# A change to a kernel

A Trainium2 kernel in raw Bass. Each change is traced through the code before it is run; then its result is given, and at the end why.

## The inputs

The reference program's inputs, by name, type and shape:

~~~text
L0_attn_x: float32 [2, 4096, 512]
L0_attn_Wq: float32 [512, 512]
L0_attn_Wk: float32 [512, 512]
L0_attn_Wv: float32 [512, 512]
L0_attn_Wa: float32 [512, 16]
L0_attn_ba: float32 [16]
L0_attn_Wb: float32 [512, 16]
L0_attn_bb: float32 [16]
L0_attn_Wg: float32 [512, 512]
L0_attn_Wo: float32 [512, 512]
L0_attn_g_norm: float32 [512]
L0_ffn_slot_init: float32 [64, 512]
L0_ffn_slot_scale: float32 [64, 1]
L0_ffn_w1: float32 [256, 1024]
L0_ffn_b1: float32 [256]
L0_ffn_w2: float32 [64, 256]
L0_ffn_b2: float32 [64]
L0_ffn_gru_wih: float32 [1536, 512]
L0_ffn_gru_whh: float32 [1536, 512]
L0_ffn_gru_bih: float32 [1536]
L0_ffn_gru_bhh: float32 [1536]
L0_ffn_wv: float32 [512, 512]
L0_ffn_bv: float32 [512]
L0_ffn_wo: float32 [512, 512]
L0_ffn_bo: float32 [512]
L0_ffn_tau: float32 [1]
~~~

## The kernel

This version passes the check below. Parts that the changes do not touch are left out, as marked.

~~~python
import numpy as np
import concourse.bass as bass
from concourse import mybir
from concourse.alu_op_type import AluOpType as ALU
from contextlib import ExitStack
f32 = mybir.dt.float32
i32 = mybir.dt.int32
ACT = mybir.ActivationFunctionType
AX = mybir.AxisListType
B, T, D = 2, 4096, 512
H, HD = 16, 32
NS, HID = 64, 256
P = 128
KC = D // P
NT = T // P
CH = 32
NC = P // CH
BIG = -3.0e38
def build(nc, x, Wq, Wk, Wv, Wa, ba, Wb, bb, Wg, Wo, g_norm, slot_init, slot_scale, w1, b1, w2, b2,
          wih, whh, bih, bhh, wv, bv, wo, bo, tau, out):
    ctx = ExitStack()
    with ctx:
# ... lines 23 to 36 left out
        WK = 4 * D + 2 * H
        W_K, W_Q, W_G, W_AB, W_V = 0, D, 2 * D, 3 * D, 3 * D + 2 * H
# ... lines 39 to 48 left out
        before = sb("before", P)
        upto = sb("upto", P)
        after = sb("after", P)
# ... lines 52 to 78 left out
        dm = [sb(f"dm{b}", H * (HD + 1)) for b in range(B)]
        E = [sb(f"E{b}", D) for b in range(B)]
        uw = [sb(f"uw{b}", 2 * D) for b in range(B)]
# ... lines 82 to 85 left out
        pk = [sb(f"pk{b}", 2 * D) for b in range(B)]
# ... lines 87 to 96 left out
        glx = sb("glx", NC * B * H)
# ... lines 98 to 100 left out
        def bc(col):
            return col.unsqueeze(2).to_broadcast([P, H, HD])
        def allheads(mask):
            return mask.unsqueeze(1).to_broadcast([P, H, HD])
        SMALL = {}
        at = 0
        for name, n in [("stats", 6), ("mv", 2), ("vs", 1), ("rstd", 1), ("nm", 1), ("nmr", 1),
# ... lines 108 to 110 left out
            SMALL[name] = (at, n)
            at += n
# ... lines 113 to 147 left out
        T = {name: sem2(name) for name in "gram_ps uw_ps nn pt qg uw ql".split()}
# ... lines 149 to 152 left out
        gq_turn, y1_turn = sem2("gq_turn"), sem2("y1_turn")
# ... lines 154 to 176 left out
        y_at = [banks(3, 2), banks(6, 2)]
# ... lines 178 to 182 left out
        gq_at = [[banks(6, 1), banks(5, 1)], [banks(2, 1), banks(5, 1)]]
# ... lines 184 to 218 left out
        wih_region = [(kqT[0], 2), (kqT[1], 2), (qg[0], 2), (qg[1], 2), (uw[0], 2), (uw[1], 2)]
# ... lines 220 to 241 left out
        wvn = [pk[k // 2][:, (k % 2) * D:(k % 2 + 1) * D] for k in range(KC)]
# ... lines 243 to 259 left out
        x2_mid = whole(kqT[0]) + whole(kqT[1]) + whole(qg[0]) + whole(qg[1]) + whole(uw[0]) + whole(uw[1])
# ... lines 261 to 263 left out
        at_all = [vk[0][:, 0:2 * D], vk[1][:, 0:2 * D], pk[0], pk[1]]
# ... lines 265 to 270 left out
        def mid(e, m):
            o_pe, o_act, o_dve = 9 * m, 8 * m, 9 * m
            if e is nc.tensor:
                mm, tr = nc.tensor.matmul, nc.tensor.transpose
                def turn(h):
# ... lines 276 to 278 left out
                def gate_product(dst, j, c, n):
                    for k in range(KC):
                        if j == 0 and k % 2 == 0:
                            e.wait_ge(mid_act, o_act + 1 + k // 2)
                        last = mm(dst, giT[:, k * P:(k + 1) * P], wihT_at(k, j)[:, c:c + n], start=(k == 0), stop=(k == KC - 1))
                    last.then_inc(mid_pe, 1)
                def value(k):
                    return mm(Bk[1][:, :], hTT[:, k * P:(k + 1) * P], voT_at(k), start=(k == 0), stop=(k == KC - 1))
                e.wait_ge(mid_dve, o_dve + 1)
                turn(0)
                e.wait_ge(mid_dve, o_dve + 2)
                turn(1)
# ... lines 291 to 298 left out
                turn(0)
# ... lines 300 to 302 left out
                turn(1)
# ... lines 304 to 324 left out
        def _(sp):
# ... lines 326 to 342 left out
            def load_rest(part):
                if part == 0:
                    for e in range(2):
                        load(pk[e][:, :].rearrange("p (k n) -> p k n", k=2),
# ... lines 347 to 359 left out
            def load_weights():
                wk = w_all[:, :].rearrange("p (k n) -> p k n", k=KC)
                for at, n, w in ((W_K, D, Wk), (W_V, D, Wv), (W_Q, D, Wq), (W_G, D, Wg), (W_AB, H, Wa), (W_AB + H, H, Wb)):
                    loadw(wk[:, :, at:at + n], w.rearrange("(k p) n -> p k n", p=P))
# ... lines 364 to 410 left out
            def since(sem_, value):
                if not isinstance(value, int) or value > 0:
                    sp.wait_ge(sem_, value)
# ... lines 414 to 466 left out
            def drain_loads():
                for b in range(B):
                    sp.wait_ge(y1_turn[b], 2 * NC * NT)
                for g in range(3):
                    at_load(g)
                for b in range(B):
                    sp.wait_ge(ch_ps[b], NC * NT)
# ... lines 474 to 629 left out
        def _(pe):
            mm, tr = nc.tensor.matmul, nc.tensor.transpose
# ... lines 632 to 650 left out
            def gh_part(r):
                pe.wait_ge(wt_ev, HSJ + 2 + r)
                for k in range(KC):
                    last = mm(gh_at, hsT[:, k * P:(k + 1) * P], whh_ring[r % 2][:, k * P:(k + 1) * P],
                              start=(k == 0), stop=(k == KC - 1))
                last.then_inc(gh_ps, 1)
            def value_part(k):
# ... lines 658 to 662 left out
                for e in range(KC):
                    last = mm(vo_at, wvn[e][:, k * P:(k + 1) * P], woT_at(e), start=(e == 0), stop=(e == KC - 1))
                last.then_inc(vo_ps, 1)
            def value_bias():
                pe.wait_ge(set_dve, 2)
                pe.wait_ge(vo_ev, KC)
                for e in range(KC):
                    last = mm(vo_at, bvx[:, e * P:(e + 1) * P], woT_at(e), start=(e == 0), stop=(e == KC - 1))
# ... lines 671 to 685 left out
            def route_hidden(n):
                for b in range(B):
                    pe.wait_ge(S["rxnT"], both(n, b))
                    for j2 in range(2):
                        for k in range(KC):
                            last = mm(ST[b][:, j2 * P:(j2 + 1) * P], w1T[:, k * HID + j2 * P:k * HID + (j2 + 1) * P],
                                      xnT[b][:, k * P:(k + 1) * P], start=(k == 0), stop=(k == KC - 1))
                    last.then_inc(S["h_ps"], 1)
            def route_logits(n):
                for b in range(B):
# ... lines 696 to 698 left out
                    for j2 in range(2):
                        last = mm(lgr_at[b], hT[b][:, j2 * P:(j2 + 1) * P], w2T[:, j2 * NS:(j2 + 1) * NS],
                                  start=(j2 == 0), stop=(j2 == 1))
                    last.then_inc(S["lg_ps"], 1)
            def route_slots(n):
                for b in range(B):
                    pe.wait_ge(S["al"], both(n, b))
                    mm(A[0][b * NS:(b + 1) * NS, :], alpha[:, b * NS:(b + 1) * NS], rx[n % 4][b][:, :],
                       start=(n == 1), stop=True, skip_group_check=True).then_inc(sl_ps, 1)
# ... lines 708 to 714 left out
            mm(A[0][:, :], aT_in[0:NS, :], hs[0:NS, :], start=True, stop=True).then_inc(set_pe, 1)
# ... lines 716 to 740 left out
            mm(Bk[1][:, 0:1], sums[:, :], ones[:, 0:1], start=True, stop=True).then_inc(last_sums, 1)
            mid(pe, 0)
            def q32(t, r, col, n):
                return t[CH * r:CH * (r + 1), col:col + n]
            def eight(t):
                return t.rearrange("p (h e) -> p h e", h=H // 2)
            def since(sem_, value):
                if not isinstance(value, int) or value > 0:
                    pe.wait_ge(sem_, value)
# ... lines 750 to 755 left out
            def ffn(n):
                pe.wait_ge(at_in, 16 * n)
                free((n - 2, (S["x2"], both(n - 2, 0))), (n - 1, (S["qn"], both(n - 1, 1))))
                free((n - 2, (T["uw"][1], nth(n - 2, 1))), (n - 1, (S["va"], both(n - 1, 1))))
                for b in range(B):
                    mm(ffn_at[b], aT_in[b * NS:(b + 1) * NS, :], sv[b * NS:(b + 1) * NS, :], start=True, stop=True)\
# ... lines 762 to 769 left out
            def project(b, at, n, dst, ks):
                for k in ks:
                    last = mm(dst, xnT[b][:, k * P:(k + 1) * P], w_all[:, k * WK + at:k * WK + at + n],
# ... lines 773 to 812 left out
            def proj_g(n, b, part):
# ... lines 814 to 819 left out
                for k in range(KC):
                    at = k * WK + W_G + part * P
                    last = mm(g_at[b][:, part * P:(part + 1) * P], w_all[:, at:at + P], xnT[b][:, k * P:(k + 1) * P],
# ... lines 823 to 825 left out
            def cum(n):
                pe.wait_ge(S["la"], n)
                free((n - 1, (T["uw"][1], nth(n - 1, 0))), (n, (S["kn"], both(n, 1))))
                for k, mask in enumerate((before, upto, after)):
                    mm(cum_at[:, 2 * k * H:2 * (k + 1) * H], mask[:, :], gla[:, :], start=(k == 0), stop=False, skip_group_check=True)
                for hq in range(NC):
                    last = mm(q32(cum_at, hq, 6 * H, 2 * H), ones[:, 0:HD], glx[:, hq * 2 * H:(hq + 1) * 2 * H],
                              start=False, stop=True, skip_group_check=True)
                last.then_inc(S["cum_ps"], 1)
            def dec(n, b):
# ... lines 836 to 840 left out
                mm(dec_at[b], after[:, :], dr[b][:, :], start=True, stop=True).then_inc(S["dec_ps"], 1)
            def gram(n, b, piece):
                part = piece // 2
                if piece == 0:
                    pe.wait_ge(S["kt"], both(n, b))
                    pe.wait_ge(S["qt"], both(n, b))
                    if b == 0:
                        free((n - 1, (T["uw"][0], nth(n - 1, 0))), (n, (S["kn"], both(n, 0))))
                    else:
                        free((n, (S["e4"], n)))
                if piece == 2:
                    if b == 0:
                        free((n - 2, (S["top"], both(n - 2 + NT, 1))), (n - 1, (T["qg"][0], nth(n - 1, 0))))
                    else:
                        free((n - 1, (S["ysq"], both(n - 1, 0))), (n, (S["va"], both(n, 0))))
                for h in range(piece * NC, (piece + 1) * NC):
                    at = (h - part * H // 2) * 2 * HD
                    for c in range(NC):
                        last = mm(q32(gram_at[b][part], c, at, 2 * HD), q32(kqT[b], c, h * 2 * HD, HD),
                                  q32(kqT[b], c, h * 2 * HD, 2 * HD), start=True, stop=True)
                if piece % 2 == 1:
                    last.then_inc(T["gram_ps"][b], 1)
            def apply_uw(n, b, piece):
                part = piece // 2
                if piece == 0:
                    pe.wait_ge(e_in[b], 16 * n)
                    pe.wait_ge(S["va"], both(n, b))
                    pe.wait_ge(S["vb"], both(n, b))
                    pe.wait_ge(S["kp"], both(n, b))
                    if b == 0:
                        free((n + 1, (S["kn"], both(n + 1, 0))), (n - 1, (S["yv"], both(n - 1, 1))))
                    else:
                        free((n + 1, (S["kn"], both(n + 1, 1))), (n - 1, (S["top"], both(n - 1 + NT, 0))))
                if piece == 2:
                    if b == 0:
                        free((n + 1, (S["va"], both(n + 1, 0))), (n - 1, (S["x2"], both(n - 1, 1))))
                    else:
                        free((n, (S["yv"], both(n, 0))))
                for h in range(piece * NC, (piece + 1) * NC):
                    at = (h - part * H // 2) * 2 * HD
                    for c in range(NC):
                        last = mm(q32(uw_at[b][part], c, at, 2 * HD), q32(E[b], c, h * HD, HD),
                                  vk3[b][CH * c:CH * (c + 1), n % 2::2 - n % 2, h, :], start=True, stop=True)
                if piece % 2 == 1:
                    last.then_inc(T["uw_ps"][b], 1)
            def qe_T(n, b, part):
                if part == 0:
                    pe.wait_ge(S["qe"], both(n, b))
                    if b == 0:
                        free((n - 1, (S["rxnT"], both(n - 1 + NT, 1))), (n, (T["pt"][0], nth(n, 1))))
                    else:
                        free((n + 1, (S["draw"], both(n + 1, 0))), (n, (S["gate"], both(n, 0))))
                else:
                    if b == 0:
                        free((n + 1, (S["xnT"], both(n + 1, 0))), (n - 1, (T["qg"][1], nth(n - 1, 1))))
                    else:
                        free((n + 1, (S["draw"], both(n + 1, 1))), (n, (T["qg"][0], nth(n, 1))))
                for k in range(2):
                    hb = 2 * part + k
# ... lines 900 to 907 stand in the diff
                    pe.wait_ge(S["kd"], both(n, b))
                    if part == 0:
                        if b == 0:
                            free((n, (T["uw"][0], nth(n, 1))))
                            free((n + 1, (S["va"], both(n + 1, 1))), (n - 1, (T["uw"][1], nth(n - 1, 1))))
                        else:
                            free((n + 1, (T["pt"][0], nth(n + 1, 1))), (n - 1, (S["top"], both(n - 1 + NT, 1))))
# ... lines 915 to 936 stand in the diff
                    pe.wait_ge(y1_turn[b], 2 * NC * n)
                since(scp[b], NC * (n - 1) + c)
                x = (c + 1) % 2
                for hb in range(KC):
                    for hq in range(NC):
                        at = (hb * NC + c) * 2 * HD
                        last = mm(q32(y_at[b], hq, at, 2 * HD), q32(st[b], hq, x * P + hb * HD, HD), q32(qg[b], hq, at, 2 * HD),
                                  start=False, stop=True, skip_group_check=True)
                last.then_inc(ch_ps[b], 1)
            def y_norm(n, b):
                pe.wait_ge(S["sqs"], both(n, b))
                if b == 0:
                    free((n, (S["ysq"], both(n, 0))))
                else:
                    free((n, (S["ysq"], both(n, 1))))
                mm(ones_at[b], sq[b][:, 0:P], ones[:, 0:1], start=True, stop=True).then_inc(S["ones_ps"], 1)
            def out_proj(n, b, part):
# ... lines 954 to 959 left out
                last = mm(wo_at[b], gate[b][:, part * P:(part + 1) * P], w_out[:, part * D:(part + 1) * D],
# ... lines 961 to 970 left out
            def hidden(n, b, part):
# ... lines 972 to 977 left out
                for k in range(KC):
                    last = mm(h_at[b][:, part * P:(part + 1) * P], w1T[:, k * HID + part * P:k * HID + (part + 1) * P],
# ... lines 980 to 982 left out
            def logits(n, b):
                pe.wait_ge(S["hT"], both(n + NT, b))
                if b == 1:
                    free((n + 1, (T["qg"][0], nth(n + 1, 0))), (n, (S["rxnT"], both(n + NT, 1))))
                for j2 in range(2):
                    last = mm(lg_at[b], hT2[b][:, j2 * P:(j2 + 1) * P], w2T[:, j2 * NS:(j2 + 1) * NS],
                              start=(j2 == 0), stop=(j2 == 1))
                last.then_inc(S["lg_ps"], 1)
            def slots(n):
                pe.wait_ge(S["al"], both(n + NT, 1))
                free((n + 2, (T["pt"][1], nth(n + 2, 0))), (n + 1, (T["uw"][1], nth(n + 1, 0))), (n, (S["top"], both(n + NT, 0))))
                for b in range(B):
                    mm(slot_at[b * NS:(b + 1) * NS, :], alpha[:, b * NS:(b + 1) * NS], rxn[b][:, :], start=True, stop=True).then_inc(S["slot_ps"], 1)
            def alpha_T(n):
                pe.wait_ge(S["al"], both(n + NT, 1))
                free((n + 2, (S["vb"], both(n + 2, 1))), (n, (S["slc"], n)))
                tr(aT_at, alpha[:, :], ident[:, :]).then_inc(aT_ps, 1)
            def last_pe():
                gram(NT - 2, 0, 0)
                logits(NT - 4, 1)
                proj_q(NT - 2, 1, 2)
                apply_gy(NT - 3, 0, 6)
                apply_gy(NT - 3, 0, 7)
                proj_q(NT - 2, 1, 3)
                apply_uw(NT - 3, 1, 0)
                gram(NT - 2, 0, 1)
                chain(NT - 3, 0, 0)
                dec(NT - 2, 0)
                gram(NT - 2, 0, 2)
                chain(NT - 3, 0, 1)
                apply_uw(NT - 3, 1, 1)
                qe_T(NT - 3, 1, 0)
                chain(NT - 3, 0, 2)
                cum(NT - 2)
                gram(NT - 2, 0, 3)
                chain(NT - 3, 0, 3)
                dec(NT - 2, 1)
                gram(NT - 2, 1, 0)
                gram(NT - 2, 1, 1)
                gram(NT - 2, 1, 2)
                gram(NT - 2, 1, 3)
                out_proj(NT - 3, 0, 0)
# ... lines 1025 to 1038 stand in the diff
                apply_gy(NT - 3, 1, 6)
                apply_gy(NT - 3, 1, 7)
                ffn(NT - 1)
                chain(NT - 3, 1, 0)
                chain(NT - 3, 1, 1)
                proj_vb(NT - 2, 1, 0)
                chain(NT - 3, 1, 2)
                proj_vb(NT - 2, 1, 1)
                proj_g(NT - 2, 0, 0)
                chain(NT - 3, 1, 3)
                proj_g(NT - 2, 0, 1)
                proj_g(NT - 2, 1, 0)
                out_proj(NT - 3, 1, 0)
                out_proj(NT - 3, 1, 1)
                out_proj(NT - 3, 1, 2)
                y_norm(NT - 3, 1)
                proj_g(NT - 2, 1, 1)
# ... lines 1056 to 1071 left out
                qe_T(NT - 2, 0, 0)
# ... lines 1073 to 1077 left out
                qe_T(NT - 2, 0, 1)
                logits(NT - 3, 0)
# ... lines 1080 to 1105 left out
                logits(NT - 3, 1)
# ... lines 1107 to 1117 left out
                chain(NT - 2, 0, 2)
                gram(NT - 1, 0, 3)
                chain(NT - 2, 0, 3)
                gram(NT - 1, 1, 0)
                gram(NT - 1, 1, 1)
                qe_T(NT - 2, 1, 0)
                out_proj(NT - 2, 0, 0)
                gram(NT - 1, 1, 2)
                out_proj(NT - 2, 0, 1)
                y_norm(NT - 2, 0)
                out_proj(NT - 2, 0, 2)
                gram(NT - 1, 1, 3)
# ... lines 1130 to 1140 stand in the diff
                apply_gy(NT - 2, 1, 6)
                apply_gy(NT - 2, 1, 7)
                ffn(NT)
                chain(NT - 2, 1, 0)
                proj_g(NT - 1, 0, 0)
                chain(NT - 2, 1, 1)
                proj_g(NT - 1, 0, 1)
                chain(NT - 2, 1, 2)
                proj_g(NT - 1, 1, 0)
                proj_vb(NT - 1, 1, 0)
                proj_vb(NT - 1, 1, 1)
                chain(NT - 2, 1, 3)
                proj_g(NT - 1, 1, 1)
                first_xT(NT, 0)
                proj_g(NT - 1, 0, 2)
                proj_g(NT - 1, 0, 3)
                out_proj(NT - 2, 1, 0)
                y_norm(NT - 2, 1)
# ... lines 1159 to 1179 left out
                qe_T(NT - 1, 0, 0)
                qe_T(NT - 1, 0, 1)
                logits(NT - 2, 0)
# ... lines 1183 to 1191 left out
                proj_q(NT, 1, 0)
                proj_k(NT, 1, 3)
                proj_q(NT, 1, 1)
                apply_uw(NT - 1, 0, 0)
                apply_uw(NT - 1, 0, 1)
                apply_uw(NT - 1, 0, 2)
                apply_uw(NT - 1, 0, 3)
                proj_q(NT, 1, 2)
                apply_gy(NT - 1, 0, 0)
                apply_gy(NT - 1, 0, 1)
                apply_gy(NT - 1, 0, 2)
                apply_gy(NT - 1, 0, 3)
                proj_q(NT, 1, 3)
                apply_gy(NT - 1, 0, 4)
                apply_gy(NT - 1, 0, 5)
                gram(NT, 0, 0)
                apply_gy(NT - 1, 0, 6)
                dec(NT, 0)
                apply_gy(NT - 1, 0, 7)
                logits(NT - 2, 1)
                apply_uw(NT - 1, 1, 0)
                chain(NT - 1, 0, 0)
                gram(NT, 0, 1)
                chain(NT - 1, 0, 1)
                chain(NT - 1, 0, 2)
                gram(NT, 0, 2)
                chain(NT - 1, 0, 3)
                apply_uw(NT - 1, 1, 1)
                dec(NT, 1)
                cum(NT)
                gram(NT, 0, 3)
                gram(NT, 1, 0)
                gram(NT, 1, 1)
                gram(NT, 1, 2)
                gram(NT, 1, 3)
                qe_T(NT - 1, 1, 0)
                out_proj(NT - 1, 0, 0)
                qe_T(NT - 1, 1, 1)
# ... lines 1230 to 1240 stand in the diff
                apply_gy(NT - 1, 1, 5)
                apply_gy(NT - 1, 1, 6)
                proj_g(NT, 0, 0)
                apply_gy(NT - 1, 1, 7)
                slots(NT - 2)
                proj_g(NT, 0, 1)
                proj_vb(NT, 1, 0)
                chain(NT - 1, 1, 0)
                proj_g(NT, 1, 0)
                proj_g(NT, 1, 1)
                chain(NT - 1, 1, 1)
                chain(NT - 1, 1, 2)
# ... lines 1253 to 1264 left out
                y_norm(NT - 1, 1)
# ... lines 1266 to 1268 left out
                qe_T(NT, 0, 0)
# ... lines 1270 to 1275 left out
                qe_T(NT, 0, 1)
# ... lines 1277 to 1280 left out
                logits(NT - 1, 0)
                apply_gy(NT, 0, 4)
                apply_gy(NT, 0, 5)
                apply_gy(NT, 0, 6)
                apply_gy(NT, 0, 7)
                qe_T(NT, 1, 0)
                chain(NT, 0, 0)
                apply_uw(NT, 1, 0)
                chain(NT, 0, 1)
                logits(NT - 1, 1)
                chain(NT, 0, 2)
                chain(NT, 0, 3)
                apply_uw(NT, 1, 1)
# ... lines 1294 to 1306 stand in the diff
                apply_gy(NT, 1, 5)
                apply_gy(NT, 1, 6)
                apply_gy(NT, 1, 7)
                slots(NT - 1)
                chain(NT, 1, 0)
                chain(NT, 1, 1)
                chain(NT, 1, 2)
                chain(NT, 1, 3)
                alpha_T(NT - 1)
                out_proj(NT, 1, 0)
                out_proj(NT, 1, 1)
                last_xT(NT, 0)
                y_norm(NT, 1)
# ... lines 1320 to 1323 left out
                logits(NT, 0)
# ... lines 1325 to 1327 left out
                logits(NT, 1)
                slots(NT)
                alpha_T(NT)
            def first_pe():
# ... lines 1332 to 1385 left out
                qe_T(1, 0, 0)
# ... lines 1387 to 1399 left out
                qe_T(1, 0, 1)
# ... lines 1401 to 1421 left out
                qe_T(1, 1, 0)
# ... lines 1423 to 1425 left out
                chain(1, 0, 1)
                dec(2, 1)
                cum(2)
                chain(1, 0, 2)
                gram(2, 1, 0)
                chain(1, 0, 3)
                apply_gy(1, 1, 0)
                qe_T(1, 1, 1)
                out_proj(1, 0, 0)
                gram(2, 1, 1)
                gram(2, 1, 2)
                out_proj(1, 0, 1)
# ... lines 1438 to 1448 stand in the diff
                ffn(3)
                apply_gy(1, 1, 6)
                apply_gy(1, 1, 7)
                proj_g(2, 0, 0)
                chain(1, 1, 0)
                proj_g(2, 0, 1)
                chain(1, 1, 1)
                proj_g(2, 1, 0)
                proj_vb(2, 1, 0)
                chain(1, 1, 2)
                proj_g(2, 1, 1)
                chain(1, 1, 3)
# ... lines 1461 to 1465 left out
                y_norm(1, 1)
# ... lines 1467 to 1479 left out
                qe_T(2, 0, 0)
# ... lines 1481 to 1486 left out
                logits(1, 0)
                proj_q(3, 0, 0)
                first_xT(3, 1)
                qe_T(2, 0, 1)
# ... lines 1491 to 1517 left out
                logits(1, 1)
# ... lines 1519 to 1533 left out
                y_norm(2, 0)
                qe_T(2, 1, 0)
# ... lines 1536 to 1541 left out
                qe_T(2, 1, 1)
# ... lines 1543 to 1550 left out
                slots(1)
# ... lines 1552 to 1566 left out
                y_norm(2, 1)
# ... lines 1568 to 1590 left out
                logits(2, 0)
                proj_va(4, 1, 0)
                proj_q(4, 0, 3)
                proj_va(4, 1, 1)
                hidden(2, 1, 1)
                proj_k(4, 1, 0)
                proj_q(4, 1, 0)
                qe_T(3, 0, 0)
                proj_k(4, 1, 1)
                proj_q(4, 1, 1)
                proj_k(4, 1, 2)
                proj_k(4, 1, 3)
                apply_uw(3, 0, 0)
                apply_uw(3, 0, 1)
                apply_uw(3, 0, 2)
# ... lines 1606 to 1614 stand in the diff
                logits(2, 1)
                apply_gy(3, 0, 5)
                apply_uw(3, 1, 0)
                apply_uw(3, 1, 1)
                dec(4, 0)
                apply_gy(3, 0, 6)
                apply_gy(3, 0, 7)
                gram(4, 0, 0)
                gram(4, 0, 1)
                chain(3, 0, 0)
                chain(3, 0, 1)
                qe_T(3, 1, 0)
                chain(3, 0, 2)
                gram(4, 0, 2)
                chain(3, 0, 3)
                cum(4)
                dec(4, 1)
                gram(4, 0, 3)
                gram(4, 1, 0)
                out_proj(3, 0, 0)
                gram(4, 1, 1)
                out_proj(3, 0, 1)
                gram(4, 1, 2)
                gram(4, 1, 3)
                y_norm(3, 0)
                apply_gy(3, 1, 0)
# ... lines 1641 to 1650 stand in the diff
                apply_gy(3, 1, 6)
                apply_gy(3, 1, 7)
                slots(2)
                chain(3, 1, 0)
                proj_g(4, 0, 0)
                proj_g(4, 0, 1)
                ffn(5)
                chain(3, 1, 1)
                proj_vb(4, 1, 0)
                chain(3, 1, 2)
                chain(3, 1, 3)
                proj_g(4, 1, 0)
# ... lines 1663 to 1670 left out
                y_norm(3, 1)
# ... lines 1672 to 1689 left out
                qe_T(4, 0, 0)
                hidden(3, 1, 0)
                qe_T(4, 0, 1)
                logits(3, 0)
# ... lines 1694 to 1715 left out
            def step_pe(p, q, r, s):
# ... lines 1717 to 1726 left out
                if s is not None:
                    logits(s, 1)
# ... lines 1729 to 1740 left out
                    cum(q)
                    dec(q, 1)
                    gram(q, 0, 2)
                    gram(q, 0, 3)
                    gram(q, 1, 0)
                    gram(q, 1, 1)
                if r is not None:
                    qe_T(r, 1, 0)
                    y_norm(r, 0)
                    qe_T(r, 1, 1)
                if q is not None:
                    gram(q, 1, 2)
# ... lines 1753 to 1765 stand in the diff
                    apply_gy(r, 1, 5)
                    apply_gy(r, 1, 6)
                    apply_gy(r, 1, 7)
                if s is not None:
                    slots(s)
                if p is not None:
                    ffn(p)
                if r is not None:
                    chain(r, 1, 0)
                if q is not None:
                    proj_g(q, 0, 0)
                    proj_g(q, 0, 1)
# ... lines 1778 to 1796 left out
                if r is not None:
                    out_proj(r, 1, 0)
                    out_proj(r, 1, 1)
                    y_norm(r, 1)
# ... lines 1801 to 1819 left out
                if q is not None:
                    qe_T(q, 0, 0)
                    qe_T(q, 0, 1)
# ... lines 1823 to 1829 left out
                if r is not None:
                    logits(r, 0)
# ... lines 1832 to 1863 left out
            mm(lg_at[0][:, 0:1], sums[:, :], ones[:, 0:1], start=True, stop=True).then_inc(last_sums, 1)
            mid(pe, 1)
            for i in range(NT):
                if i % (NT // 4) == 0:
                    pe.wait_ge(at_x[i // (NT // 4)], 16)
                at = i % (NT // 4) * P
                for b in range(B):
                    if i >= 2:
                        pe.wait_ge(S["x1"], both(NT + i - 1, b))
                    mm(f2_bank[i % 2][b][:, :], at_all[i // (NT // 4)][b * NS:(b + 1) * NS, at:at + P], sv[b * NS:(b + 1) * NS, :],
                       start=True, stop=True).then_inc(S["ffn_ps"], 1)
        @block.scalar
        def _(sc):
# ... lines 1877 to 1927 left out
            def since(sem_, value):
                if not isinstance(value, int) or value > 0:
                    sc.wait_ge(sem_, value)
# ... lines 1931 to 1972 left out
                sc.wait_ge(S["ones_ps"], both(n, b))
                since(S["yrs"], both(n - 1, b))
                act(s(b, "yv"), ones_at[b], ACT.Identity, bias=eps[:, 0:1], scale=1.0 / D).then_inc(S["yv"], 1)
            def decay_exp(n):
                sc.wait_ge(S["cum_ps"], n)
                since(S["kp"], both(n - 1, 1))
                since(S["qe"], both(n - 1, 1))
                since(S["qaT"], both(n - 1, 1))
                since(S["kd"], both(n - 1, 1))
                act(e4, cum_at, ACT.Exp).then_inc(S["e4"], 1)
            def dec_exp(n, b):
                sc.wait_ge(S["dec_ps"], both(n, b))
# ... lines 1985 to 1994 stand in the diff
                    .then_inc(T["ql"][b], 1)
            def slot_copy(n):
                if n == NT:
                    return
                sc.wait_ge(S["slot_ps"], both(n, 1))
                since(S["sla"], n - 1)
                act(slt[:, :], slot_at, ACT.Copy).then_inc(S["slc"], 1)
            def y_square(n, b):
                sc.wait_ge(S["y3"], both(n, b))
                since(S["ones_ps"], both(n - 1, b))
                act(heads(sq[b]), heads(y_at[b], 2)[:, :, 0:HD], ACT.Square).then_inc(S["ysq"], 1)
            def last_normal(n, b):
# ... lines 2007 to 2030 left out
            def last_act():
# ... lines 2032 to 2035 left out
                move_uw(NT - 3, 1, 0)
# ... lines 2037 to 2041 left out
                move_uw(NT - 3, 1, 1)
# ... lines 2043 to 2067 left out
                key_square(NT - 1, 1)
                move_va(NT - 1, 1)
                move_uw(NT - 2, 0, 0)
                move_uw(NT - 2, 0, 1)
                gates_ln(NT - 1)
                move_gq(NT - 2, 0, 0)
                move_gq(NT - 2, 0, 1)
                query_square(NT - 1, 1)
                last_exp(NT - 3, 1)
                move_uw(NT - 2, 1, 0)
                dec_exp(NT - 1, 0)
                dec_exp(NT - 1, 1)
# ... lines 2080 to 2087 stand in the diff
                first_normal(NT, 0)
                move_vb(NT - 1, 1)
                y_square(NT - 2, 1)
                last_move(NT - 2, 0)
                y_mean(NT - 2, 1)
                move_xT(NT, 0)
                gate_of(NT - 1, 0)
                last_aT(NT - 3)
                gate_of(NT - 1, 1)
                last_normal(NT - 2, 1)
                last_gelu(NT - 2, 0)
                key_square(NT, 0)
# ... lines 2100 to 2109 left out
                move_uw(NT - 1, 0, 0)
                move_uw(NT - 1, 0, 1)
# ... lines 2112 to 2118 left out
                move_uw(NT - 1, 1, 0)
# ... lines 2120 to 2123 left out
                move_uw(NT - 1, 1, 1)
# ... lines 2125 to 2137 left out
                move_uw(NT, 0, 0)
                move_uw(NT, 0, 1)
# ... lines 2140 to 2143 left out
                move_uw(NT, 1, 0)
# ... lines 2145 to 2148 left out
                move_uw(NT, 1, 1)
# ... lines 2150 to 2165 left out
            def first_act():
# ... lines 2167 to 2196 left out
                move_uw(1, 0, 0)
                move_uw(1, 0, 1)
# ... lines 2199 to 2203 left out
                move_uw(1, 1, 0)
# ... lines 2205 to 2208 left out
                move_uw(1, 1, 1)
# ... lines 2210 to 2233 left out
                move_uw(2, 0, 0)
                key_square(3, 1)
                move_uw(2, 0, 1)
# ... lines 2237 to 2241 left out
                move_uw(2, 1, 0)
# ... lines 2243 to 2247 left out
                move_uw(2, 1, 1)
# ... lines 2249 to 2275 left out
                move_uw(3, 0, 0)
                move_uw(3, 0, 1)
# ... lines 2278 to 2282 left out
                move_uw(3, 1, 0)
# ... lines 2284 to 2288 left out
                move_uw(3, 1, 1)
# ... lines 2290 to 2311 left out
                move_uw(4, 0, 0)
                move_va(5, 1)
                last_gelu(3, 1)
                move_uw(4, 0, 1)
# ... lines 2316 to 2319 left out
            def step_act(p, q, r, s):
# ... lines 2321 to 2323 left out
                if q is not None:
                    query_square(q, 1)
                if r is not None:
                    move_uw(r, 1, 0)
                if s is not None:
                    last_exp(s, 1)
                if q is not None:
                    dec_exp(q, 0)
                if r is not None:
                    y_square(r, 0)
                if q is not None:
                    decay_exp(q)
# ... lines 2336 to 2343 stand in the diff
                    slot_copy(s)
                if q is not None:
                    move_vb(q, 1)
                if p is not None:
                    first_normal(p, 0)
                if s is not None:
                    last_aT(s)
                if r is not None:
                    y_square(r, 1)
                if p is not None:
                    move_xT(p, 0)
                if r is not None:
# ... lines 2356 to 2379 left out
                if q is not None:
                    move_uw(q, 0, 0)
                    move_uw(q, 0, 1)
# ... lines 2383 to 2398 left out
        def _(pl):
# ... lines 2400 to 2427 left out
            def since(sem_, value):
                if not isinstance(value, int) or value > 0:
                    pl.wait_ge(sem_, value)
# ... lines 2431 to 2455 left out
            def beta_mask(n, b):
# ... lines 2457 to 2459 left out
                own(g.tensor_tensor(D33[b][:, :, 1:HD + 1], allheads(tri[:, :]), bc(gbe[:, b * H:(b + 1) * H]), ALU.mult))
            def decay_mask(n, b):
                pl.wait_ge(S["draw"], both(n, b))
                g.tensor_tensor(D33[b][:, :, 1:HD + 1], heads(dr[b]), D33[b][:, :, 1:HD + 1], ALU.mult).then_inc(S["d33"], 1)
# ... lines 2464 to 2468 left out
            def key_written(n, b):
# ... lines 2470 to 2473 left out
                since(y1_turn[b], 2 * NC * (n - 1))
                g.tensor_tensor(heads(pk[b], 2)[:, :, HD:2 * HD], heads(kn[b]), bc(s(b, "bel")), ALU.mult).then_inc(S["kd"], 1)
# ... lines 2476 to 2481 left out
            def query_decayed(n, b):
                pl.wait_ge(S["e4"], n)
                pl.wait_ge(S["qn"], both(n, b))
                since(y1_turn[b], 2 * NC * (n - 1))
# ... lines 2486 to 2755 left out
        def _(ve):
# ... lines 2757 to 2818 left out
            def top_of(n, b, logits):
                lg, rep = lgt[b][:, 0:NS], lgt[b][:, NS:2 * NS]
                ve.wait_ge(S["lg_ps"], both(n, b))
                own(stt(lg, logits, itau[:, :], b2s[:, :], ALU.mult, ALU.add))
# ... lines 2823 to 2915 left out
            def since(sem_, value):
                if not isinstance(value, int) or value > 0:
                    ve.wait_ge(sem_, value)
# ... lines 2919 to 2943 left out
            def gates_decay(n):
# ... lines 2945 to 2948 left out
                tt(glx[:, :].rearrange("p (q x c) -> p q x c", q=NC, c=NC),
                   gla.rearrange("p (x q) -> p q x", q=NC).unsqueeze(3).to_broadcast([P, NC, B * KC, NC]),
                   chunk[:, 0:P:CH].unsqueeze(1).unsqueeze(1).to_broadcast([P, NC, B * KC, NC]), ALU.mult).then_inc(S["la"], 1)
# ... lines 2952 to 2973 left out
            def key_turn(n, b):
                since(T["gram_ps"][b], 2 * (n - 1))
                ve.wait_ge(S["kn"], both(n, b))
                v.transpose(heads(kqT[b], 2)[:, :, 0:HD], heads(kn[b])).then_inc(S["kt"], 1)
            def query_turn(n, b):
                since(T["gram_ps"][b], 2 * (n - 1))
                ve.wait_ge(S["qn"], both(n, b))
                v.transpose(heads(kqT[b], 2)[:, :, HD:2 * HD], heads(qs[b])).then_inc(S["qt"], 1)
            def some(part):
                return slice(part * H // 2, (part + 1) * H // 2)
            def eight(t):
                return t.rearrange("p (h e) -> p h e", h=H // 2)
            def coupling(n, b, part):
                ve.wait_ge(T["gram_ps"][b], nth(n, part))
                if part == 0:
                    ve.wait_ge(S["d33"], both(n, b))
                    since(n_out, 32 * (n - 1))
                stt(heads(nn[b])[:, some(part), :], eight(gram_at[b][part])[:, :, 0:HD], -1.0, D33[b][:, some(part), 0:HD],
# ... lines 2992 to 2998 stand in the diff
                if first == 1:
                    ve.wait_ge(n_in, 32 * n)
                    v.memset(yblk[:, 0:2 * D:CH + 1], 1.0)
                N = nblk.rearrange("p (s t) -> p s t", s=CH)
                Y = yblk.rearrange("p (r t) -> p r t", r=CH)
                for s_ in range(first, last):
                    rows, cols = s_, CH - 1 - s_
                    o = outer[:, 0:rows * cols].rearrange("p (r t) -> p r t", r=rows)
                    own(tt(o, Y[:, 0:rows, s_:s_ + 1].to_broadcast([P, rows, cols]),
                           N[:, s_:s_ + 1, s_ + 1:CH].to_broadcast([P, rows, cols]), ALU.mult))
                    ins = tt(Y[:, 0:rows, s_ + 1:CH], Y[:, 0:rows, s_ + 1:CH], o, ALU.add)
                    if s_ < CH - 2:
# ... lines 3011 to 3013 left out
            def chunk_kept(n, b, part):
                ve.wait_ge(T["ql"][b], nth(n, part))
                if part == 0:
                    ve.wait_ge(S["qaT"], both(n, b))
                    since(ch_ps[b], NC * (n - 1))
                tt(heads(qg[b], 2)[:, some(part), HD:2 * HD], eight(gq_at[b][part])[:, :, HD:2 * HD],
                   heads(qa[b][:, D:2 * D])[:, some(part), :], ALU.add).then_inc(T["qg"][b], 1)
            def state(n, b, c):
                ve.wait_ge(ch_ps[b], NC * (n - 1) + c + 1)
                new = y_at[b].rearrange("p (k c e) -> p k c e", k=KC, c=NC)[:, :, c, HD:2 * HD]
                v.transpose(st[b][:, (c % 2) * P:(c % 2 + 1) * P].rearrange("p (k e) -> p k e", k=KC), new).then_inc(scp[b], 1)
            def gated(n, b):
                ve.wait_ge(ch_ps[b], NC * n)
                ve.wait_ge(S["gate"], both(n, b))
                tt(heads(gate[b]), heads(y_at[b], 2)[:, :, 0:HD], heads(gate[b]), ALU.mult).then_inc(S["y3"], 1)
# ... lines 3029 to 3597 left out
~~~

## The check

Each version is built for the chip and then run in the instruction-level simulator with its race detector on. The run must end, and the outputs must be finite and agree with the reference within bounds. A version can fail by a data race, a semaphore race, a deadlock, NaN or inf, wrong values, a read of memory that it has not written, or a refusal by the build. The simulator fills memory that was never written with NaN and refuses most reads of bytes that still belong to an earlier tile.

## Change 1, to the kernel above

~~~diff
--- before.py
+++ after.py
@@ -900,8 +900,8 @@
                     mm(eight(gq_at[b][part])[:, k * NC:(k + 1) * NC, 0:HD], qa[b][:, hb * P:(hb + 1) * P],
                        ident[:, :].rearrange("p (c e) -> p c e", c=NC), start=(k == 0), stop=False, skip_group_check=True)
             def apply_gy(n, b, piece):
-                part, r = piece // NC, piece % NC
-                turn = 2 * NC * (n - 1) + piece
+                part, r = piece % 2, piece // 2
+                turn = 2 * NC * (n - 1) + piece - 1
                 if r == 0:
                     pe.wait_ge(T["uw"][b], nth(n, part))
                     pe.wait_ge(T["pt"][b], nth(n, part))
@@ -915,22 +915,20 @@
                             free((n + 1, (T["pt"][0], nth(n + 1, 0))), (n, (T["uw"][0], nth(n, 0))))
                 else:
                     pe.wait_ge(gq_turn[b], turn)
-                for k in range(2):
-                    for c in range(NC):
-                        hq = (c + r) % NC
-                        at = ((2 * part + k) * NC + hq) * 2 * HD
-                        last = mm(q32(gq_at[b][part], hq, (k * NC + c) * 2 * HD, 2 * HD), q32(uw[b], c, at + HD, HD),
-                                  q32(pk[b], c, at, 2 * HD), start=False, stop=True, skip_group_check=True)
-                last.then_inc(gq_turn[b], 1)
-                if r > 0:
                     pe.wait_ge(y1_turn[b], turn)
                 for k in range(2):
                     for c in range(NC):
                         hq = (c + r) % NC
                         at = ((2 * part + k) * NC + hq) * 2 * HD
-                        last = mm(q32(y_at[b], hq, ((2 * part + k) * NC + c) * 2 * HD, 2 * HD), q32(uw[b], c, at, HD),
-                                  q32(pk[b], c, at, 2 * HD), start=(k == 0 and r == 0), stop=False, skip_group_check=True)
-                last.then_inc(y1_turn[b], 1)
+                        gq = mm(q32(gq_at[b][part], hq, (k * NC + c) * 2 * HD, 2 * HD), q32(uw[b], c, at + HD, HD),
+                                q32(pk[b], c, at, 2 * HD), start=False, stop=True, skip_group_check=True)
+                    for c in range(NC):
+                        hq = (c + r + 2) % NC
+                        at = ((2 * part + k) * NC + hq) * 2 * HD
+                        y1 = mm(q32(y_at[b], hq, ((2 * part + k) * NC + c) * 2 * HD, 2 * HD), q32(uw[b], c, at, HD),
+                                q32(pk[b], c, at, 2 * HD), start=(k == 0 and r == 0), stop=False, skip_group_check=True)
+                gq.then_inc(gq_turn[b], 1)
+                y1.then_inc(y1_turn[b], 1)
             def chain(n, b, c):
                 if c == 0:
                     pe.wait_ge(T["qg"][b], 2 * n)
@@ -1025,14 +1023,14 @@
                 out_proj(NT - 3, 0, 1)
                 apply_gy(NT - 3, 1, 0)
                 y_norm(NT - 3, 0)
+                apply_uw(NT - 3, 1, 2)
+                apply_uw(NT - 3, 1, 3)
+                qe_T(NT - 3, 1, 1)
                 apply_gy(NT - 3, 1, 1)
                 out_proj(NT - 3, 0, 2)
-                apply_uw(NT - 3, 1, 2)
                 out_proj(NT - 3, 0, 3)
                 apply_gy(NT - 3, 1, 2)
-                apply_uw(NT - 3, 1, 3)
                 apply_gy(NT - 3, 1, 3)
-                qe_T(NT - 3, 1, 1)
                 apply_gy(NT - 3, 1, 4)
                 slots(NT - 4)
                 apply_gy(NT - 3, 1, 5)
@@ -1130,11 +1128,11 @@
                 apply_gy(NT - 2, 1, 0)
                 apply_uw(NT - 2, 1, 2)
                 out_proj(NT - 2, 0, 3)
+                apply_uw(NT - 2, 1, 3)
+                qe_T(NT - 2, 1, 1)
                 apply_gy(NT - 2, 1, 1)
                 apply_gy(NT - 2, 1, 2)
-                qe_T(NT - 2, 1, 1)
                 apply_gy(NT - 2, 1, 3)
-                apply_uw(NT - 2, 1, 3)
                 slots(NT - 3)
                 apply_gy(NT - 2, 1, 4)
                 apply_gy(NT - 2, 1, 5)
@@ -1230,11 +1228,11 @@
                 y_norm(NT - 1, 0)
                 out_proj(NT - 1, 0, 1)
                 apply_gy(NT - 1, 1, 0)
+                apply_uw(NT - 1, 1, 2)
+                apply_uw(NT - 1, 1, 3)
                 apply_gy(NT - 1, 1, 1)
                 out_proj(NT - 1, 0, 2)
-                apply_uw(NT - 1, 1, 2)
                 out_proj(NT - 1, 0, 3)
-                apply_uw(NT - 1, 1, 3)
                 apply_gy(NT - 1, 1, 2)
                 apply_gy(NT - 1, 1, 3)
                 apply_gy(NT - 1, 1, 4)
@@ -1294,13 +1292,13 @@
                 qe_T(NT, 1, 1)
                 out_proj(NT, 0, 0)
                 apply_gy(NT, 1, 0)
+                apply_uw(NT, 1, 2)
+                apply_uw(NT, 1, 3)
                 apply_gy(NT, 1, 1)
                 out_proj(NT, 0, 1)
                 apply_gy(NT, 1, 2)
                 y_norm(NT, 0)
                 out_proj(NT, 0, 2)
-                apply_uw(NT, 1, 2)
-                apply_uw(NT, 1, 3)
                 apply_gy(NT, 1, 3)
                 out_proj(NT, 0, 3)
                 apply_gy(NT, 1, 4)
@@ -1438,11 +1436,11 @@
                 out_proj(1, 0, 2)
                 y_norm(1, 0)
                 gram(2, 1, 3)
+                apply_uw(1, 1, 2)
+                apply_uw(1, 1, 3)
                 apply_gy(1, 1, 1)
                 out_proj(1, 0, 3)
                 apply_gy(1, 1, 2)
-                apply_uw(1, 1, 2)
-                apply_uw(1, 1, 3)
                 apply_gy(1, 1, 3)
                 apply_gy(1, 1, 4)
                 apply_gy(1, 1, 5)
@@ -1606,9 +1604,9 @@
                 apply_uw(3, 0, 3)
                 proj_q(4, 1, 2)
                 apply_gy(3, 0, 0)
+                qe_T(3, 0, 1)
                 apply_gy(3, 0, 1)
                 apply_gy(3, 0, 2)
-                qe_T(3, 0, 1)
                 apply_gy(3, 0, 3)
                 apply_gy(3, 0, 4)
                 proj_q(4, 1, 3)
@@ -1641,10 +1639,10 @@
                 out_proj(3, 0, 2)
                 qe_T(3, 1, 1)
                 apply_uw(3, 1, 2)
+                apply_uw(3, 1, 3)
                 apply_gy(3, 1, 1)
                 out_proj(3, 0, 3)
                 apply_gy(3, 1, 2)
-                apply_uw(3, 1, 3)
                 apply_gy(3, 1, 3)
                 apply_gy(3, 1, 4)
                 apply_gy(3, 1, 5)
@@ -1753,13 +1751,13 @@
                     gram(q, 1, 3)
                 if r is not None:
                     apply_gy(r, 1, 0)
+                    apply_uw(r, 1, 2)
+                    apply_uw(r, 1, 3)
                     apply_gy(r, 1, 1)
                     out_proj(r, 0, 0)
                     out_proj(r, 0, 1)
                     apply_gy(r, 1, 2)
                     apply_gy(r, 1, 3)
-                    apply_uw(r, 1, 2)
-                    apply_uw(r, 1, 3)
                     out_proj(r, 0, 2)
                     out_proj(r, 0, 3)
                     apply_gy(r, 1, 4)
@@ -1985,10 +1983,10 @@
                 act(dr[b][:, :], dec_at[b], ACT.Exp).then_inc(S["draw"], 1)
             def move_uw(n, b, part):
                 sc.wait_ge(T["uw_ps"][b], nth(n, part))
-                since(y1_turn[b], 2 * NC * (n - 2) + NC * (part + 1))
+                since(y1_turn[b], 2 * NC * (n - 2) + 2 * NC - 1 + part)
                 act(uw[b][:, part * D:(part + 1) * D], uw_at[b][part], ACT.Copy).then_inc(T["uw"][b], 1)
             def move_gq(n, b, part):
-                sc.wait_ge(gq_turn[b], 2 * NC * (n - 1) + NC * (part + 1))
+                sc.wait_ge(gq_turn[b], 2 * NC * (n - 1) + 2 * NC - 1 + part)
                 since(ch_ps[b], NC * (n - 1))
                 rows = slice(part * H // 2, (part + 1) * H // 2)
                 act(heads(qg[b], 2)[:, rows, 0:HD], gq_at[b][part].rearrange("p (h e) -> p h e", h=H // 2)[:, :, 0:HD], ACT.Copy)\
@@ -2080,8 +2078,8 @@
                 decay_exp(NT - 1)
                 y_square(NT - 2, 0)
                 y_mean(NT - 2, 0)
+                move_uw(NT - 2, 1, 1)
                 move_gq(NT - 2, 1, 0)
-                move_uw(NT - 2, 1, 1)
                 last_normal(NT - 2, 0)
                 move_gq(NT - 2, 1, 1)
                 slot_copy(NT - 3)
@@ -2336,8 +2334,8 @@
                     dec_exp(q, 1)
                 if r is not None:
                     y_mean(r, 0)
+                    move_uw(r, 1, 1)
                     move_gq(r, 1, 0)
-                    move_uw(r, 1, 1)
                     move_gq(r, 1, 1)
                     last_normal(r, 0)
                 if s is not None:
@@ -2992,7 +2990,7 @@
                     ALU.mult, ALU.mult).then_inc(T["nn"][b], 1)
             def reading(n, b, part):
                 ve.wait_ge(T["gram_ps"][b], nth(n, part))
-                since(y1_turn[b], 2 * NC * (n - 2) + NC * (part + 1))
+                since(y1_turn[b], 2 * NC * (n - 2) + 2 * NC - 1 + part)
                 tt(heads(pk[b], 2)[:, some(part), 0:HD], eight(gram_at[b][part])[:, :, HD:2 * HD], D33[b][:, some(part), 1:HD + 1], ALU.mult)\
                     .then_inc(T["pt"][b], 1)
             def invert(n, first, last):
~~~

### Trace

1. Hunks in diff order.
- `apply_gy` head: `part, r` become `piece % 2, piece // 2`; `turn` drops by one.
- `apply_gy` body: the gq and y1 matmuls are interleaved per `k`, y1 takes `hq = (c + r + 2) % NC`, and both increments move to the end. Touches `gq_at`, `y_at`, `gq_turn`, `y1_turn`.
- `last_pe`, tile NT-3: `apply_uw(.,1,2)`, `apply_uw(.,1,3)` and `qe_T(.,1,1)` go before piece 1.
- `last_pe`, NT-2: `apply_uw(.,1,3)` and `qe_T(.,1,1)` go before piece 1.
- `last_pe`, NT-1: both `apply_uw` go before piece 1.
- `last_pe`, NT: both `apply_uw` go before piece 1.
- `first_pe`, tile 1: both `apply_uw` go before piece 1. Tile 3, b=0: `qe_T(3,0,1)` goes before piece 1. Tile 3, b=1: `apply_uw(3,1,3)` goes before piece 1.
- `step_pe`: both `apply_uw` go before piece 1.
- `move_uw`, `move_gq`, `reading`: thresholds become `2 * NC - 1 + part` past their base.
- `last_act` and `step_act`: `move_uw(.,1,1)` goes before `move_gq(.,1,0)`.

2. Piece map, NC = 4. Pieces 0 to 7 give (part,r) = (0,0), (1,0), (0,1), (1,1), (0,2), (1,2), (0,3), (1,3). Each pair occurs once. Before piece p of tile n, 8(n-1)+p pieces have been issued. The wait for `turn` = 8(n-1)+p-1 means that pieces through p-2 are complete. For p=2 that is piece 0; for p=7 it is piece 5. Is p-1 allowed to be in flight? It has the other part. In `y_at[b]`, a two-bank region, part 0 covers columns 0 to 511 and part 1 columns 512 to 1023, one bank each at 512 fp32 per bank. `gq_at[b]` lists separate banks for its parts: for b=0 banks 6 and 5, for b=1 banks 2 and 5. The Trainium skill's PSUM page forbids different row tiles in one bank and quadrant at once; pieces p and p-1 do not share a bank. Closed by the bank split.

3. Inside one piece, do two row tiles meet in one bank and quadrant? At r=0, gq row c goes to quadrant c, and y1 row c to quadrant (c+2)%4. Each bank therefore sees one row tile per quadrant, and k=0 and k=1 use the same pairing. At r=3, gq row 0 goes to quadrant 3 and y1 row 0 to quadrant 1, again a permutation. Closed. The y1 shift leaves the sum complete: over r=0..3 each (c,hq) occurs once, with `at` recomputed from the shifted `hq`.

4. The start flags. At r=0, k=0, the four y1 matmuls have `start=True` in four distinct quadrants of the part's bank. The k=1 and r>0 matmuls then find clear bits at their own columns and overwrite. A later part-1 start clears only the other bank. For r>0 the `y1_turn` wait still stands; at r=0 no earlier piece of that tile wrote the bank. The frees for both y banks stand under `if part == 0` in the r=0 branch, so piece 0 performs them before piece 1 on the same queue. Closed.

5. Increments. `gq.then_inc` and `y1.then_inc` hang on the last matmul of each kind. The TensorE page states that matmuls start and complete in program order, so each increment covers all of its piece's matmuls of that kind. The last part-0 piece is 6, reached at base+7, and the last part-1 piece is 7, at base+8. `2 * NC - 1 + part` gives exactly 7 and 8 in `move_gq`, `move_uw` and `reading`. Closed.

6. Piece 1 now executes `pe.wait_ge(T["uw"][b], nth(n, part))` with part 1, so `apply_uw(n,b,3)`, which increments `uw_ps`, must be issued earlier on the PE. It also adds to `gq_at[b][1]`, which `qe_T(n,b,1)` starts. Tile NT-3: uw 2, uw 3, qe_T, then piece 1: order right. NT-2: uw 2 before, uw 3 and qe_T now before piece 1. Tile 3, b=0: uw 0 to 3 come first, then piece 0, qe_T, piece 1. `step_pe`: `qe_T(r,1,1)` stands above, and both uw pieces precede piece 1. NT-1 and NT have `qe_T(.,1,1)` ahead of piece 0. Tile 2's b=1 sequence is left out.

7. On ScalarE, `move_gq(n,1,0)` now needs piece 6, which follows piece 1, which needs `move_uw(n,1,1)`. ScalarE is strict FIFO, so `move_uw(.,1,1)` must come first. The two swaps in `last_act` and `step_act` supply that. Other places are partly left out.

8. The moved `apply_uw` carry their own waits. With piece 2 and b=1, `apply_uw` runs `free((n, (S["yv"], both(n, 0))))`. Who raises `yv` for (n,0)? The ScalarE body ending in `act(s(b, "yv"), ones_at[b], ACT.Identity, ...).then_inc(S["yv"], 1)` begins with `sc.wait_ge(S["ones_ps"], both(n, b))`, and `ones_ps` is incremented by `y_norm` on the PE. Thus `y_norm(n,0)` must be issued on the PE before `apply_uw(n,1,2)`. Does each moved place keep that order?
- NT-3: `y_norm(NT - 3, 0)` is the context line just above the insertion. Right.
- NT-2: `y_norm(NT - 2, 0)` is printed well before. Right.
- NT-1: `y_norm(NT - 1, 0)` is above. Right.
- Tile 1: `y_norm(1, 0)` is above. Tile 3: `y_norm(3, 0)` is above. `step_pe`: `y_norm(r, 0)` precedes `qe_T(r, 1, 1)`. Right.
- NT: the new order is `apply_gy(NT, 1, 0)`, `apply_uw(NT, 1, 2)`, `apply_uw(NT, 1, 3)`, `apply_gy(NT, 1, 1)`, `out_proj(NT, 0, 1)`, `apply_gy(NT, 1, 2)`, `y_norm(NT, 0)`. Wrong way round. Formerly `y_norm(NT, 0)` and `out_proj(NT, 0, 2)` stood before `apply_uw(NT, 1, 2)`.

9. Could the wait be void at NT? The body of `free` is left out. Its calls list alternatives by tile, such as `(n + 1, ...)` with a fallback `(n, ...)` or `(n - 1, ...)`, which fits choosing by whether that tile exists. Here the only entry is tile n itself, and NT = 32 is a real tile, processed by `apply_gy(NT, ...)` and `y_norm(NT, 0)`. A skipped wait would leave the entry without purpose.
Could an earlier `yv` count satisfy it? `both(n, 0)` is the value used for the matching `ones_ps` wait, so it names tile n's own event; earlier tiles do not reach it.

10. Following the stop: PE halts at `apply_uw(NT, 1, 2)` waiting for `yv` of (NT,0). ScalarE's mean for (NT,0) waits for `ones_ps` of (NT,0). That increment sits in `y_norm(NT, 0)`, later in the same PE stream. The TensorE reorder window pulls only LDWEIGHTS ahead and does not carry a later matmul past the blocked one. The cycle has no other exit, on any schedule.

11. The renumbered pieces, banks, flags and thresholds hold together. The one fault is certain: in the tail for tile NT, `apply_uw(NT, 1, 2)` was moved above the `y_norm(NT, 0)` it depends on. Tiles before it can proceed in the printed order, so the forecast is a run that stops near the end with PE and ScalarE waiting on each other. The remaining doubt is the unprinted `free`.

Verdict before the run: it deadlocks (chance of passing: 5 in 100).

### Result

The version deadlocked.

~~~text
DeadlockException: Deadlock detected!
simulate(): machine quiescent with 15 timeline(s) still parked — deadlock:
  Core 0: PE waits for DVE, DVE waits for ACT, ACT waits for PE.
  Core 0: PE is stuck at I-5747 (Matmult, kernel.py:986): qg0 (Sem199) is 4 and must be >= 5. DVE I-44414 (TensorTensor, kernel.py:3017) would add 1, but comes 1 instruction after I-44413, where DVE is stuck; 59 more instructions would add to it.
  Core 0: DVE is stuck at I-44413 (EventSemaphore, just before kernel.py:3017): ql0 (Sem203) is 4 and must be >= 5. ACT I-33567 (Activation, kernel.py:1992) would add 1, but comes 1 instruction after I-33566, where ACT is stuck; 59 more instructions would add to it.
  Core 0: ACT is stuck at I-33566 (EventSemaphore, just before kernel.py:1992): gq_turn0 (Sem205) is 21 and must be >= 23. PE I-5762 (Matmult, kernel.py:923) would add 1, but comes 14 instructions after I-5747, where PE is stuck; 234 more instructions would add to it.
  Core 0: PL is stuck at I-38072 (TensorScalarPtr, kernel.py:2449): ssq (Sem150) is 7 and must be >= 8. DVE I-44416 (TensorReduce, kernel.py:2966) would add 1, but comes 2 instructions after I-44413, where DVE is stuck; 56 more instructions would add to it.
  Core 0:
~~~

## Trying a fix

PE stands in `logits(2, 1)`: `free` wants `qg0` at `nth(3, 0)` = 5. DVE's `chunk_kept(3, 0, 0)` wants `ql0` 5; ACT's `move_gq(3, 0, 0)` wants `gq_turn0` 16+7 = 23. It is 21: pieces 0 to 4. Interleaving parts put part 0's end at piece 6, behind `logits(2, 1)`. Pieces must rise, or `logits` sink below them. Pieces 5 to 7 wait only on turns. `logits(NT - 4, 1)` repeats the slip; `gram(NT, 0, 0)` likely shares the risk. `slots(NT - 4)` and `slots(NT - 3)` want `reading` of b=1's next tile, which now needs piece 6. Step 8's `y_norm(NT, 0)` must also precede `apply_uw(NT, 1, 2)`.

~~~diff
--- before.py
+++ after.py
@@ -997,9 +997,9 @@
                 tr(aT_at, alpha[:, :], ident[:, :]).then_inc(aT_ps, 1)
             def last_pe():
+                apply_gy(NT - 3, 0, 6)
+                apply_gy(NT - 3, 0, 7)
                 gram(NT - 2, 0, 0)
                 logits(NT - 4, 1)
                 proj_q(NT - 2, 1, 2)
-                apply_gy(NT - 3, 0, 6)
-                apply_gy(NT - 3, 0, 7)
                 proj_q(NT - 2, 1, 3)
                 apply_uw(NT - 3, 1, 0)
@@ -1033,8 +1033,8 @@
                 apply_gy(NT - 3, 1, 3)
                 apply_gy(NT - 3, 1, 4)
-                slots(NT - 4)
                 apply_gy(NT - 3, 1, 5)
                 apply_gy(NT - 3, 1, 6)
                 apply_gy(NT - 3, 1, 7)
+                slots(NT - 4)
                 ffn(NT - 1)
                 chain(NT - 3, 1, 0)
@@ -1134,9 +1134,9 @@
                 apply_gy(NT - 2, 1, 2)
                 apply_gy(NT - 2, 1, 3)
-                slots(NT - 3)
                 apply_gy(NT - 2, 1, 4)
                 apply_gy(NT - 2, 1, 5)
                 apply_gy(NT - 2, 1, 6)
                 apply_gy(NT - 2, 1, 7)
+                slots(NT - 3)
                 ffn(NT)
                 chain(NT - 2, 1, 0)
@@ -1203,8 +1203,8 @@
                 apply_gy(NT - 1, 0, 4)
                 apply_gy(NT - 1, 0, 5)
+                apply_gy(NT - 1, 0, 6)
+                apply_gy(NT - 1, 0, 7)
                 gram(NT, 0, 0)
-                apply_gy(NT - 1, 0, 6)
                 dec(NT, 0)
-                apply_gy(NT - 1, 0, 7)
                 logits(NT - 2, 1)
                 apply_uw(NT - 1, 1, 0)
@@ -1293,4 +1293,5 @@
                 out_proj(NT, 0, 0)
                 apply_gy(NT, 1, 0)
+                y_norm(NT, 0)
                 apply_uw(NT, 1, 2)
                 apply_uw(NT, 1, 3)
@@ -1298,5 +1299,4 @@
                 out_proj(NT, 0, 1)
                 apply_gy(NT, 1, 2)
-                y_norm(NT, 0)
                 out_proj(NT, 0, 2)
                 apply_gy(NT, 1, 3)
@@ -1611,11 +1611,11 @@
                 apply_gy(3, 0, 4)
                 proj_q(4, 1, 3)
+                apply_gy(3, 0, 5)
+                apply_gy(3, 0, 6)
+                apply_gy(3, 0, 7)
                 logits(2, 1)
-                apply_gy(3, 0, 5)
                 apply_uw(3, 1, 0)
                 apply_uw(3, 1, 1)
                 dec(4, 0)
-                apply_gy(3, 0, 6)
-                apply_gy(3, 0, 7)
                 gram(4, 0, 0)
                 gram(4, 0, 1)
~~~

Pieces 5 to 7 now reach `gq_turn0` 24 before `logits(2, 1)`, so `move_gq` can pass and release DVE and PE. Raised pieces wait on turns alone, so they should add no cycle; the counts are unchanged. The main risk lies in left-out text: the placement of pieces around `logits(NT - 3, 1)` and `logits(s, 1)` in `step_pe`, and the ScalarE order near `move_uw(NT, 1, 1)`, may hide another deadlock. A pass is somewhat likelier than not. Chance of passing: 57 in 100.

The patched version passed the check.

The run confirms that the patched version ends with correct outputs, in the simulator and not on a chip. The patch removes the cycle by reordering calls on the PE queue and keeps the new piece order: `logits(2, 1)`, `logits(NT - 4, 1)`, `gram(NT, 0, 0)` and both `slots` calls now follow their tile's late pieces. No hunk was run alone. `logits(2, 1)` needs only pieces 5 and 6 ahead of it. The `gram(NT, 0, 0)` link guesses at left-out lines.

## Why change 1 failed

A wait on the PE queue may depend only on work that can finish without a later PE instruction. `free` in `logits(n, 1)` makes part 0 of tile n+1 such a dependency, so the piece that completes that part has to be issued ahead of it.

Before the change `move_gq` asked for 16 + 4 = 20, met by pieces 0 to 3, all ahead of `logits(2, 1)`. That order protected it.

The rule comes from code and message. A chip would hang too: the engines wait on semaphores, and PE reordering moves only LDWEIGHTS.

The trace in hindsight. The outcome was reached by a wrong cause: the run stopped at tile 3, far before `y_norm(NT, 0)`.

Step 5 computed the new `move_gq` threshold correctly, but no step looked for PE waits placed before piece 6 that depend on it.

Step 11 is false: "hold together" overlooks 23 against 21 at `logits(2, 1)`; "The one fault is certain" overlooks this earlier one; "Tiles before it can proceed" fails at tile 3.

The late fault of steps 8 to 10 was never reached by a run. The patched version puts `y_norm(NT, 0)` ahead of `apply_uw(NT, 1, 2)`, so it lacks that order, and its pass does not test the fault alone. Those steps rested partly on the unprinted `free`; the message shows `free` waiting on its first entry in `logits`.

To carry over. When work on two parts is interleaved and a part completes later in the queue, as here where its threshold rises from four pieces to seven, check each PE instruction between the old and new completion points for waits that depend, through any engine, on work that waits for the new threshold. Here that includes `reading` behind `slots` as well as `move_gq` behind `logits`.
